# A change to a kernel

A Trainium2 kernel in raw Bass. Each change is traced through the code before it is run; then its result is given, and at the end why.

## The inputs

The reference program's inputs, by name, type and shape:

~~~text
x: float32 [16, 56, 128]
ctx_768: float32 [16, 1500, 96]
L0_xattn_w_qkv: float32 [128, 384]
L0_xattn_b_qkv: float32 [384]
L0_xattn_w_so: float32 [128, 128]
L0_xattn_b_so: float32 [128]
L0_xattn_w_q: float32 [128, 128]
L0_xattn_b_q: float32 [128]
L0_xattn_w_k: float32 [96, 128]
L0_xattn_b_k: float32 [128]
L0_xattn_w_v: float32 [96, 128]
L0_xattn_b_v: float32 [128]
L0_xattn_w_co: float32 [128, 128]
L0_xattn_b_co: float32 [128]
L0_xattn_w1: float32 [128, 512]
L0_xattn_b1: float32 [512]
L0_xattn_w2: float32 [512, 512]
L0_xattn_b2: float32 [512]
L0_xattn_w3: float32 [512, 128]
L0_xattn_b3: float32 [128]
L0_xattn_ln_g: float32 [128]
L0_xattn_ln_b: float32 [128]
L1_xattn_Wq: float32 [128, 1024]
L1_xattn_Wk: float32 [96, 1024]
L1_xattn_Wv: float32 [96, 1024]
L1_xattn_Wo: float32 [1024, 128]
L1_xattn_bo: float32 [128]
L1_xattn_gamma: float32 [128]
L1_xattn_beta: float32 [128]
~~~

## The kernel

This version passes the check below. Parts that the changes do not touch are left out, as marked.

~~~python
from contextlib import ExitStack
import numpy as np
import concourse.bass as bass
from concourse import mybir
from concourse.alu_op_type import AluOpType as ALU
ACT = mybir.ActivationFunctionType
AX = mybir.AxisListType
F32 = mybir.dt.float32
F16 = mybir.dt.float16
BF16 = mybir.dt.bfloat16
B, SQ, D = 16, 56, 128
SK, DC = 1500, 96
H = 16
DH0, DH1 = 8, 64
FF = 512
EPS = 1e-5
TOK = B * SQ
TP = 2 * SQ
NT = B // 2
HALF = TOK // 2
NQ = H * SQ
KC = 125
NC = SK // KC
SP = 500
NSP = SK // SP
G = 4
GH = H // G
PAIRS = H // 2
# ... lines 29 to 33 left out
C_ID, C_M4, C_MM0, C_MM1, C_M16, C_MV, C_END = 0, 128, 132, 140, 147, 163, 165
# ... lines 35 to 44 left out
def wait_for(eng, sem, count):
    if isinstance(count, int) and count <= 0:
        return
    eng.wait_ge(sem, count)
def spread(ap, dim, n):
    shape = list(ap.shape)
    return ap.unsqueeze(dim).broadcast_to(shape[:dim] + [n] + shape[dim:])
def over_pairs(eng, body, before=(), last=1):
    for i, par in before:
        body(i, par)
    for par in (0, 1):
        body(0, par)
    with eng.Fori(1, NT - last) as i:
        body(i, 0)
        body(i, 1)
    for i in range(NT - last, NT):
        body(i, 0)
        body(i, 1)
def inside(i, par, ahead):
    return not isinstance(i, int) or 0 <= 2 * i + par + ahead < B
def program(nc, table, x, ctx_768, w_qkv, b_qkv, w_so, b_so, w_q, b_q, w_k, b_k, w_v, b_v, w_co, b_co,
            w1, b1, w2, b2, w3, b3, ln_g, ln_b, Wq, Wk, Wv, Wo, bo, gamma, beta, out):
    with ExitStack() as ctx:
        def sb_in(stack, name, shape, dt=F32):
            return stack.enter_context(nc.sbuf_tensor(name, shape, dt))
        def sb(name, shape, dt=F32):
            return sb_in(ctx, name, shape, dt)
        def sem(name):
            return ctx.enter_context(nc.semaphore(name))
        PS = ctx.enter_context(nc.psum_tensor("PS", [128, 8, 512], F32))
        tab = sb("tab", [128, C_END])
        ident = tab[:, C_ID:C_M4]
        X = sb("X", [TP, NT, D])
        T128 = sb("T128", [128, TOK])
# ... lines 79 to 82 left out
        rows = sb("rows", [TP, 9, D])
        R_BV, R_SO, R_CO, R_B3, R_G, R_B, R_BO, R_GA, R_BE = range(9)
        wso = sb("wso", [D, D])
        wco = sb("wco", [D, D])
        w1s = sb("w1s", [D, FF])
        w2s = sb("w2s", [128, 4, FF])
        w3s = sb("w3s", [128, 4, D])
        b1s = sb("b1s", [128, 4])
        b2s = sb("b2s", [128, 4])
        wq3 = sb("wq3", [D, G, 3, 32])
        bq3 = sb("bq3", [96, G])
        wk = sb("wk", [DC + 1, D])
        wv = sb("wv", [DC + 1, D])
# ... lines 96 to 215 stand in the diff
        Xd = sb_in(selfa, "Xd", [D, 2, 2, 2, SQ])
        V2 = sb_in(selfa, "V2", [TP, 2, 2, D])
        Vbd = sb_in(selfa, "Vbd", [TP, 2, 2, PAIRS, 18])
        top = sb_in(selfa, "top", [128, 2, H])
        Sm = sb_in(selfa, "Sm", [128, 2, NQ])
        Pe = sb_in(selfa, "Pe", [128, 2, NQ])
# ... lines 222 to 233 stand in the diff
            with eng.Fori(1, NT // 2) as i:
                body(i * 2, 0, True, True)
# ... lines 236 to 241 stand in the diff
                    if not early:
                        return
                    wait_for(pool, s_scores, t)
# ... lines 245 to 250 left out
                    for j in range(2):
                        v = nc.gpsimd.tensor_tensor(
                            Vbd[:, slot, j, :, 0:16].rearrange("p a (b c) -> p a b c", b=2),
                            V2[:, slot, j].rearrange("p (a b c) -> p a b c", a=PAIRS, b=2),
                            spread(spread(tab[0:TP, C_MV:C_END], 1, PAIRS), 3, DH0), ALU.mult)
                    v.then_inc(s_vbd, 1)
# ... lines 257 to 263 stand in the diff
                        nc.scalar.copy(Qp[:, slot, :, 0:SQ], QT[:, bass.ds(t * 2, 2), :]).then_inc(s_staged, 1)
                        nc.scalar.copy(Xd[:, slot], spread(T128[:].rearrange("p (b q) -> p b q", b=B)[:, bass.ds(t * 2, 2), :], 2, 2)).then_inc(s_staged, 1)
                    if late:
# ... lines 267 to 277 left out
            def _(pe):
                def step(t, slot, early, late):
# ... lines 280 to 300 left out
                    if late:
# ... lines 302 to 308 left out
                        mm.then_inc(s_pv, 1)
                        pe.wait_ge(s_ao, t)
                        pe.transpose(PS[:, SB, 256:384], ao[:].rearrange("p a b c -> p (a b c)"), ident).then_inc(s_aoT, 1)
# ... lines 312 to 321 stand in the diff
                        wait_for(dve, s_vbd, t - 1)
                        nc.vector.tensor_tensor(V2[:, slot], PS[0:TP, 7, 0:2 * D].rearrange("p (j d) -> p j d", j=2),
                                                spread(rows[:, R_BV, :], 1, 2), ALU.add).then_inc(s_vkept, 1)
# ... lines 325 to 351 left out
        def row(k):
# ... lines 353 to 390 left out
        with nc.Block() as block:
            @block.tensor
            def _(pe):
                project_tiles(pe, att, wso[:], a_proj)
                pe.wait_ge(a_x, 1)
                turn_tiles(pe, X, a_turned, 0)
                pe.wait_ge(a_kept, 1)
                for g in range(G):
                    for half in range(2):
                        mm = pe.matmul(PS[0:96, 2 * g + half, 0:HALF], wq3[:, g].rearrange("p a b -> p (a b)"),
                                       T128[:, half * HALF:(half + 1) * HALF], start=True, stop=True)
                    mm.then_inc(a_q, 1)
            @block.vector
            def _(dve):
                dve.wait_ge(a_proj, 1)
                n = add_residual(dve, 0, R_SO, a_link)
                n = norm_vector(dve, n, X[:], X[:], R_G, R_B, a_link, a_var, a_root)
                nc.vector.tensor_copy(stat[:, 0, :], stat[:, 3, :]).then_inc(a_x, 1)
                dve.wait_ge(a_turned, 1)
                nc.vector.tensor_copy(T128[:].rearrange("p (h c) -> p h c", h=2), PS[:, 0:2, 0:HALF]).then_inc(a_kept, 1)
                for g in range(G):
                    dve.wait_ge(a_qkept, g + 1)
                    nc.vector.tensor_copy(Q16[:, g, :], Q32[:, g, :]).then_inc(a_qlink, 1)
                    dve.wait_ge(a_qlink, 2 * g + 1)
                    nc.vector.tensor_tensor(Q16[64:96, g, :], Q32[64:96, g, :], Q16[64:96, g, :], ALU.subtract).then_inc(a_qlink, 1)
            @block.scalar
            def _(act):
                norm_root(act, a_var, a_root)
                for g in range(G):
                    act.wait_ge(a_q, g + 1)
# ... lines 421 to 489 stand in the diff
                    b = i * 2 + par
                    if inside(i, par, 2):
                        wait_for(pool, s_filled, (b + 1) * 24)
# ... lines 493 to 510 left out
            def _(pe):
# ... lines 512 to 532 left out
                def score_piece(i, par, k):
                    slot, n = (par + 1) % 2, i * 2 + par + 1
                    p, part = PIECES[k]
                    if k == 0:
                        pe.wait_ge(qmx_laid, n + 1)
                    if p == 0:
                        pe.wait_ge(kst_in[part], n * 48 + 48)
# ... lines 540 to 563 stand in the diff
                        pe.wait_ge(k_split, k_before)
                    for k in range(4):
                        mm = pe.transpose(PS[0:TURN, WB, k * 128:(k + 1) * 128], Os[:, k * SQ:k * SQ + TURN], ident)
# ... lines 567 to 585 left out
                def turn_maximum(i, par):
                    n = i * 2 + par + 1
                    pe.wait_ge(m_ready, n + 1)
                    pe.wait_ge(v_kept, n * 3 + 3)
                    pe.matmul(PS[96:112, WB, 0:TP], mneg[:], ident[0:TP, 0:TP], start=True, stop=True).then_inc(m_turned, 1)
# ... lines 591 to 598 stand in the diff
                            scores_t(i, par, c)
# ... lines 600 to 608 stand in the diff
                            v_piece(i, par, V_AT[c])
                        if has_b and has_old and c == 8:
                            turn_attention(b - 1, b * 3 + 4 if has_1 else None)
                        for k in pieces[1:2]:
                            score_piece(i, par, k)
                        if has_b and c >= LAG0:
                            values(i, par, c - LAG0)
                        for k in pieces[2:]:
# ... lines 617 to 624 stand in the diff
            def _(act):
                def keep_output(n):
                    act.wait_ge(pv_done, n * NC + NC)
                    nc.scalar.copy(Os[:, 0:4 * SQ], PS[:, OB, 0:4 * SQ]).then_inc(o_kept, 1)
                def keep_attention(n):
                    act.wait_ge(an_turned, n + 1)
                    nc.scalar.copy(att[:].rearrange("p (b q) -> p b q", b=B)[:, bass.ds(n, 1), :],
                                   PS[:, WB, 0:SQ].unsqueeze(1)).then_inc(att_kept, 1)
# ... lines 633 to 640 stand in the diff
                        if has_b:
                            act.wait_ge(st_done, b * NC + c + 1)
                            wait_for(act, pv_done, b * NC + c - NPB + 1)
# ... lines 644 to 657 stand in the diff
                            k, slot = V_AT[c], (par + 1) % 2
                            act.wait_ge(v_made, b * 3 + 3 + k + 1)
# ... lines 660 to 680 stand in the diff
                    if k == 0:
                        wait_for(dve, m_link, n * 2)
                    p, part = PIECES[k]
                    nc.vector.tensor_reduce(m24[:, p, part:part + 1], PS[0:TP, 6 + k % 2, 0:SP], AX.X, ALU.max).then_inc(s_reduced, 1)
                def normalise(n):
# ... lines 686 to 690 left out
                    for j in range(2):
                        a = nc.vector.tensor_tensor(an[0:SQ, :, :, j, :], w[:, j::2, :, j * DH0:(j + 1) * DH0],
                                                    spread(rs[:, j::2, :], 3, DH0), ALU.mult)
                    a.then_inc(an_ready, 1)
# ... lines 695 to 710 stand in the diff
                        n, slot = b + 1, (par + 1) % 2
                        dve.wait_ge(s_reduced, n * 24 + 24)
# ... lines 713 to 718 left out
                        nc.vector.tensor_tensor(mneg[:, PAIRS:], mhigh[:], mtop[:], ALU.subtract).then_inc(m_ready, 1)
                        dve.wait_ge(m_turned, n + 1)
# ... lines 721 to 727 stand in the diff
        QK = late.enter_context(nc.sbuf_tensor("QK", [DC, 2, B, H, SQ], F16))
        ffn = ExitStack()
# ... lines 730 to 747 stand in the diff
                                       T128[:, half * HALF:(half + 1) * HALF], start=True, stop=True)
                    mm.then_inc(f1, 1)
# ... lines 750 to 757 left out
                for t in range(NT):
                    for k in range(4):
# ... lines 760 to 768 stand in the diff
                        wait_for(pe, g_low, n - 7)
                        pe.matmul(PS[0:DC, n % 8, 0:HALF], Wqk[:, h, :], T128[:, half * HALF:(half + 1) * HALF],
# ... lines 771 to 783 stand in the diff
                    nc.scalar.copy(QK[:, 0, 8 * (n % 2):8 * (n % 2) + 8, n // 2, :],
                                   PS[0:DC, n % 8, 0:HALF].rearrange("p (b q) -> p b q", b=8)).then_inc(g_high, 1)
            @block.vector
            def _(dve):
# ... lines 788 to 800 left out
                for n in range(2 * H):
                    dve.wait_ge(g_high, n + 1)
                    at = slice(8 * (n % 2), 8 * (n % 2) + 8)
# ... lines 804 to 839 left out
        with nc.Block() as block:
            @block.sync
            def _(sp):
                def load_queries(i, par):
                    slot, n = (par + 1) % 2, i * 2 + par + 1
                    wait_for(sp, n_st, (n - 1) * 2 * NC)
                    at = bass.ds(n, 1)
                    sp.dma_start(Qh[0:DC, slot].rearrange("p (h q) -> p h q", h=H).unsqueeze(1), QK[:, 0, at]).then_inc(n_q[slot], 16)
                    sp.dma_start(Ql[:, slot].rearrange("p (h q) -> p h q", h=H).unsqueeze(1), QK[:, 1, at]).then_inc(n_q[slot], 16)
                def load_context(i, par):
                    slot, n = par, i * 2 + par + 2
                    wait_for(sp, n_st, (n - 2) * 2 * NC + 2 * (LAG + 2))
                    sp.dma_start(d_cx[:, slot], ctx_768[n].rearrange("(p c) d -> p c d", c=NC)).then_inc(n_cx[slot], 16)
                def body(i, par):
# ... lines 854 to 867 left out
            def _(pool):
                def body(i, par):
# ... lines 870 to 881 left out
            def _(pe):
                def scores_t(i, par, c, half):
# ... lines 884 to 887 left out
                    at, cols = slice(c * KC, (c + 1) * KC), slice(half * HALF, (half + 1) * HALF)
# ... lines 889 to 892 left out
                def values(i, par, c, tiles):
# ... lines 894 to 902 left out
                    for t in tiles:
                        o = PS[:, O1 + t // 4, (t % 4) * ON:(t % 4) * ON + DC + 1]
                        cols = slice(t * 128, (t + 1) * 128)
# ... lines 906 to 921 left out
                def turn_context(i, par, k):
                    slot, pair, n = (par + 1) % 2, i + (par + 1) // 2, i * 2 + par + 1
                    if k == 0:
                        pe.wait_ge(n_cx[slot], pair * 16 + 16)
                        wait_for(pe, n_mlaid, n)
                    else:
                        pe.wait_ge(n_ctl, n * 3 + k)
                    for c in range(4):
                        mm = pe.transpose(PS[0:DC, W1, c * KC:(c + 1) * KC], d_cx[:, slot, 4 * k + c, :], ident[0:KC, 0:KC])
                    mm.then_inc(n_turned, 1)
# ... lines 932 to 1112 left out
~~~

## The check

Each version is built for the chip and then run in the instruction-level simulator with its race detector on. The run must end, and the outputs must be finite and agree with the reference within bounds. A version can fail by a data race, a semaphore race, a deadlock, NaN or inf, wrong values, a read of memory that it has not written, or a refusal by the build. The simulator fills memory that was never written with NaN and refuses most reads of bytes that still belong to an earlier tile.

## Change 1, to the kernel above

~~~diff
--- before.py
+++ after.py
@@ -96,120 +96,46 @@
         Q16 = sb("Q16", [96, G, TOK], F16)
         Wqk = sb("Wqk", [D, H, DC])
         Wvo = sb("Wvo", [DC, H, D])
+        cross = ExitStack()
+        NPB = 4
+        LAG0 = 2
+        TURN = 72
+        cx = sb_in(cross, "cx", [KC, 2, NC, DC])
+        cT = sb_in(cross, "cT", [DC + 1, 2, SK])
+        KH = sb_in(cross, "KH", [D, 2, SK], F16)
+        Kst = sb_in(cross, "Kst", [112, 2, G, SK], F16)
+        Qst = sb_in(cross, "Qst", [112, 2, G, GH * SQ], F16)
+        Qmx = sb_in(cross, "Qmx", [96, 2, G, GH * SQ], F16)
+        Vst = sb_in(cross, "Vst", [KC, 2, NC, PAIRS, 32])
+        Pb = sb_in(cross, "Pb", [KC, NPB, NQ])
+        m24 = sb_in(cross, "m24", [TP, PAIRS, NSP])
+        mtop = sb_in(cross, "mtop", [TP, PAIRS])
+        mhigh = sb_in(cross, "mhigh", [TP, PAIRS], F16)
+        mneg = sb_in(cross, "mneg", [TP, 2 * PAIRS])
+        Os = sb_in(cross, "Os", [128, 5 * SQ])
+        rs = sb_in(cross, "rs", [SQ, 4, 4])
+        an = sb_in(cross, "an", [TURN, 2, 4, 2, DH0])
+        cx_in = [sem("cx_in0"), sem("cx_in1")]
+        k_out, kst_in = sem("k_out"), [sem(f"kst_in{part}") for part in range(NSP)]
+        k_halves = nc.dram_tensor("k_halves", (2, D, 2, SK), F16, kind="Internal").ap()
+        ct_ones, v_zero, ones_set, zeros_set = sem("ct_ones"), sem("v_zero"), sem("ones_set"), sem("zeros_set")
+        ct_turned, ct_kept = sem("ct_turned"), sem("ct_kept")
+        k_made, k_high, k_split = sem("k_made"), sem("k_high"), sem("k_split")
+        v_made, v_kept, q_laid, qmx_laid = sem("v_made"), sem("v_kept"), sem("q_laid"), sem("qmx_laid")
+        s_filled, s_reduced = sem("s_filled"), sem("s_reduced")
+        m_link, m_ready, m_turned, m_laid = sem("m_link"), sem("m_ready"), sem("m_turned"), sem("m_laid")
+        st_done, exp_done, pv_done = sem("st_done"), sem("exp_done"), sem("pv_done")
+        o_kept, o_turned, r_ready, an_ready, an_turned, att_kept = (
+            sem("o_kept"), sem("o_turned"), sem("r_ready"), sem("an_ready"), sem("an_turned"), sem("att_kept"))
+        OB, WB = 4, 5
+        V_AT = {7: 0, 9: 1, 10: 2}
+        PIECES = [(p, part) for part in range(NSP) for p in range(PAIRS)]
+        BESIDE = [range(24 * min(c, 11) // 11, 24 * min(c + 1, 11) // 11) for c in range(NC + LAG0)]
         first = ctx.enter_context(ExitStack())
         wqkv = sb_in(first, "wqkv", [D, 3 * D])
         bqk = sb_in(first, "bqk", [D, 2])
         QT = sb_in(first, "QT", [D, B, SQ])
         KT = sb_in(first, "KT", [D, B, SQ])
-        setup = ExitStack()
-        Wqs = sb_in(setup, "Wqs", [D, H * DH1])
-        Wks = sb_in(setup, "Wks", [DC, H * DH1])
-        Wvs = sb_in(setup, "Wvs", [DC, H * DH1])
-        Wos = sb_in(setup, "Wos", [128, H // 2, D])
-        WqT = sb_in(setup, "WqT", [128, 8, D])
-        WkT = sb_in(setup, "WkT", [128, 8, DC])
-        WvT = sb_in(setup, "WvT", [128, 8, DC])
-        table_in, x_in, qkv_in, small_in = sem("table_in"), sem("x_in"), sem("qkv_in"), sem("small_in")
-        wq1_in, wk1_in, wv1_in, wo1_in, later_in = (
-            sem("wq1_in"), sem("wk1_in"), sem("wv1_in"), sem("wo1_in"), sem("later_in"))
-        x_turned, x_kept = sem("x_turned"), sem("x_kept")
-        wqT_made, wkT_made, wvT_made = sem("wqT_made"), sem("wkT_made"), sem("wvT_made")
-        wqT_kept, wkT_kept, wvT_kept = sem("wqT_kept"), sem("wkT_kept"), sem("wvT_kept")
-        qk_made, qk_kept = sem("qk_made"), sem("qk_kept")
-        wqk_made, wvo_made, wqk_kept, wvo_kept = sem("wqk_made"), sem("wvo_made"), sem("wqk_kept"), sem("wvo_kept")
-        with nc.Block() as block:
-            @block.sync
-            def _(sp):
-                sp.dma_start(tab[:], table).then_inc(table_in, 16)
-                sp.dma_start(X[:], x.rearrange("b q d -> (b q) d").rearrange("(t p) d -> p t d", p=TP)).then_inc(x_in, 16)
-                sp.dma_start(wqkv[:], w_qkv).then_inc(qkv_in, 16)
-                sp.dma_start(bqk[:], b_qkv[0:2 * D].rearrange("(s p) -> p s", p=D), allow_slow_non_contiguous=True).then_inc(qkv_in, 16)
-                sp.dma_start(Wqs[:], Wq).then_inc(wq1_in, 16)
-                sp.dma_start(Wks[:], Wk).then_inc(wk1_in, 16)
-                sp.dma_start(Wvs[:], Wv).then_inc(wv1_in, 16)
-                sp.dma_start(Wos[:], Wo.rearrange("(t p) d -> p t d", p=128)).then_inc(wo1_in, 16)
-            @block.gpsimd
-            def _(pool):
-                for k, row in enumerate((b_qkv[2 * D:3 * D], b_so, b_co, b3, ln_g, ln_b, bo, gamma, beta)):
-                    pool.dma_start(rows[:, k, :], row.partition_broadcast(TP)).then_inc(small_in, 16)
-                pool.dma_start(wso[:], w_so).then_inc(small_in, 16)
-                pool.dma_start(wco[:], w_co).then_inc(small_in, 16)
-                for rep in range(3):
-                    pool.dma_start(wq3[:, :, rep, :], w_q.rearrange("d (g r) -> d g r", g=G)).then_inc(small_in, 16)
-                    pool.dma_start(bq3[32 * rep:32 * rep + 32, :], b_q.rearrange("(g r) -> r g", g=G), allow_slow_non_contiguous=True).then_inc(small_in, 16)
-                pool.dma_start(wk[0:DC, :], w_k).then_inc(small_in, 16)
-                pool.dma_start(wk[DC:DC + 1, :], b_k.unsqueeze(0)).then_inc(small_in, 16)
-                pool.dma_start(wv[0:DC, :], w_v).then_inc(small_in, 16)
-                pool.dma_start(wv[DC:DC + 1, :], b_v.unsqueeze(0)).then_inc(small_in, 16)
-                pool.dma_start(w1s[:], w1).then_inc(later_in, 16)
-                pool.dma_start(w2s[:], w2.rearrange("(k p) n -> p k n", p=128)).then_inc(later_in, 16)
-                pool.dma_start(w3s[:], w3.rearrange("(k p) n -> p k n", p=128)).then_inc(later_in, 16)
-                pool.dma_start(b1s[:], b1.rearrange("(k p) -> p k", p=128), allow_slow_non_contiguous=True).then_inc(later_in, 16)
-                pool.dma_start(b2s[:], b2.rearrange("(k p) -> p k", p=128), allow_slow_non_contiguous=True).then_inc(later_in, 16)
-                pool.wait_ge(small_in, 16 * 21)
-                pool.wait_ge(later_in, 16 * 5)
-            @block.tensor
-            def _(pe):
-                pe.wait_ge(table_in, 16)
-                pe.wait_ge(x_in, 16)
-                for t in range(NT):
-                    mm = pe.transpose(PS[:, t // 4, (t % 4) * TP:(t % 4 + 1) * TP], X[:, t, :], ident[0:TP, 0:TP])
-                mm.then_inc(x_turned, 1)
-                for src, arrived, made, bank, rows_in in (
-                        (Wqs, wq1_in, wqT_made, 2, D), (Wks, wk1_in, wkT_made, 4, DC), (Wvs, wv1_in, wvT_made, 6, DC)):
-                    pe.wait_ge(arrived, 16)
-                    for t in range(8):
-                        mm = pe.transpose(PS[:, bank + t // 4, (t % 4) * rows_in:(t % 4 + 1) * rows_in],
-                                          src[:, t * 128:(t + 1) * 128], ident[0:rows_in, 0:rows_in])
-                    mm.then_inc(made, 1)
-                pe.wait_ge(qkv_in, 32)
-                pe.wait_ge(x_kept, 1)
-                pe.wait_ge(wqT_kept, 1)
-                for s in range(2):
-                    for half in range(2):
-                        mm = pe.matmul(PS[:, 2 * s + half, 0:HALF], wqkv[:, s * D:(s + 1) * D],
-                                       T128[:, half * HALF:(half + 1) * HALF], start=True, stop=True)
-                mm.then_inc(qk_made, 1)
-                pe.wait_ge(wkT_kept, 1)
-                pe.wait_ge(wvT_kept, 1)
-                for h in range(H):
-                    at = 64 * (h % 2)
-                    mm = pe.matmul(PS[:, 4 + 2 * (h % 2) + h // 8, (h // 2 % 4) * DC:(h // 2 % 4 + 1) * DC], WqT[at:at + 64, h // 2, :],
-                                   WkT[at:at + 64, h // 2, :], start=True, stop=True)
-                mm.then_inc(wqk_made, 1)
-                pe.wait_ge(wo1_in, 16)
-                pe.wait_ge(qk_kept, 2)
-                for h in range(H):
-                    at = 64 * (h % 2)
-                    mm = pe.matmul(PS[0:DC, 2 * (h % 2) + h // 8, (h // 2 % 4) * D:(h // 2 % 4 + 1) * D], WvT[at:at + 64, h // 2, :],
-                                   Wos[at:at + 64, h // 2, :], start=True, stop=True)
-                mm.then_inc(wvo_made, 1)
-            @block.vector
-            def _(dve):
-                dve.wait_ge(x_turned, 1)
-                nc.vector.tensor_copy(T128[:].rearrange("p (h c) -> p h c", h=2), PS[:, 0:2, 0:HALF]).then_inc(x_kept, 1)
-                dve.wait_ge(wkT_made, 1)
-                nc.vector.tensor_copy(WkT[:].rearrange("p (a b) c -> p a (b c)", a=2), PS[:, 4:6, 0:4 * DC]).then_inc(wkT_kept, 1)
-                dve.wait_ge(qk_made, 1)
-                nc.vector.tensor_scalar(QT[:].rearrange("p (h b) q -> p h (b q)", h=2), PS[:, 0:2, 0:HALF],
-                                        bqk[:, 0:1], None, ALU.add).then_inc(qk_kept, 1)
-                nc.vector.tensor_scalar(KT[:].rearrange("p (h b) q -> p h (b q)", h=2), PS[:, 2:4, 0:HALF],
-                                        bqk[:, 1:2], None, ALU.add).then_inc(qk_kept, 1)
-                dve.wait_ge(wvo_made, 1)
-                for j in range(2):
-                    nc.vector.tensor_copy(Wvo[:].rearrange("p (a b j) c -> p j a b c", a=2, j=2)[:, j],
-                                          PS[0:DC, 2 * j:2 * j + 2, 0:4 * D].rearrange("p a (b c) -> p a b c", b=4)).then_inc(wvo_kept, 1)
-            @block.scalar
-            def _(act):
-                act.wait_ge(wqT_made, 1)
-                nc.scalar.copy(WqT[:].rearrange("p (a b) c -> p a (b c)", a=2), PS[:, 2:4, 0:4 * D]).then_inc(wqT_kept, 1)
-                act.wait_ge(wvT_made, 1)
-                nc.scalar.copy(WvT[:].rearrange("p (a b) c -> p a (b c)", a=2), PS[:, 6:8, 0:4 * DC]).then_inc(wvT_kept, 1)
-                act.wait_ge(wqk_made, 1)
-                for j in range(2):
-                    nc.scalar.copy(Wqk[:].rearrange("p (a b j) c -> p j a b c", a=2, j=2)[:, j],
-                                   PS[:, 4 + 2 * j:6 + 2 * j, 0:4 * DC].rearrange("p a (b c) -> p a b c", b=4)).then_inc(wqk_kept, 1)
-        setup.close()
         selfa = ExitStack()
         Kbd = sb_in(selfa, "Kbd", [D, 2, H, SQ])
         Qp = sb_in(selfa, "Qp", [D, 2, 2, 64])
@@ -222,12 +148,132 @@
         PT = sb_in(selfa, "PT", [TP, PAIRS, 128])
         rsum = sb_in(selfa, "rsum", [128, PAIRS, 2])
         ao = sb_in(selfa, "ao", [128, PAIRS, 2, DH0])
-        s_zero, s_ones = sem("s_zero"), sem("s_ones")
+        s_ones = sem("s_ones")
         s_staged, s_kbd, s_vbd = sem("s_staged"), sem("s_kbd"), sem("s_vbd")
         s_v, s_vkept, s_scores = sem("s_v"), sem("s_vkept"), sem("s_scores")
         s_top, s_sm, s_exp, s_turned, s_pt = sem("s_top"), sem("s_sm"), sem("s_exp"), sem("s_turned"), sem("s_pt")
         s_pv, s_rsum, s_ao, s_aoT, s_att = sem("s_pv"), sem("s_rsum"), sem("s_ao"), sem("s_aoT"), sem("s_att")
         SB = 6
+        def load_context(sp, i, par, ahead):
+            slot, pair, n = (par + ahead) % 2, i + (par + ahead) // 2, i * 2 + par + ahead
+            wait_for(sp, ct_turned, (n - 1) * 3)
+            sp.dma_start(cx[:, slot], ctx_768[n].rearrange("(p c) d -> p c d", c=NC)).then_inc(cx_in[slot], 16)
+        def lay_keys(sp, i, par, ahead):
+            slot, n = (par + ahead) % 2, i * 2 + par + ahead
+            def lay(part):
+                cols = slice(part * SP, (part + 1) * SP)
+                for block_row, half in enumerate((0, 1, 0)):
+                    sp.dma_start(Kst[32 * block_row:32 * block_row + 32, slot, :, cols],
+                                 k_halves[slot, :, half, cols].rearrange("(g r) k -> r g k", g=G)).then_inc(kst_in[part], 16)
+            sp.wait_ge(k_split, n * 3 + 3)
+            sp.dma_start(k_halves[slot], KH[:]).then_inc(k_out, 16)
+            sp.wait_ge(k_out, n * 16 + 16)
+            lay(0)
+            for part in (1, 2):
+                wait_for(sp, st_done, (n - 2) * NC + (part + 1) * 4)
+                lay(part)
+        def turn_context(pe, i, par, k):
+            slot, pair, n = par, i + 1, i * 2 + par + 2
+            if k == 0:
+                pe.wait_ge(cx_in[slot], pair * 16 + 16)
+                wait_for(pe, k_split, n * 3)
+                wait_for(pe, m_laid, n - 1)
+            else:
+                pe.wait_ge(ct_kept, n * 3 + k)
+            for c in range(4):
+                mm = pe.transpose(PS[0:DC, WB, c * KC:(c + 1) * KC], cx[:, slot, 4 * k + c, :], ident[0:KC, 0:KC])
+            mm.then_inc(ct_turned, 1)
+        def k_piece(pe, i, par, k):
+            n = i * 2 + par + 2
+            if k == 0:
+                pe.wait_ge(ct_kept, n * 3 + 3)
+            else:
+                pe.wait_ge(k_split, n * 3 + k)
+            pe.matmul(PS[:, WB, 0:SP], wk[:], cT[:, par, k * SP:(k + 1) * SP], start=True, stop=True).then_inc(k_made, 1)
+        def keep_context(act, i, par, k):
+            act.wait_ge(ct_turned, i * 6 + par * 3 + 6 + k + 1)
+            nc.scalar.copy(cT[0:DC, par, k * SP:(k + 1) * SP], PS[0:DC, WB, 0:SP]).then_inc(ct_kept, 1)
+        def keep_keys(act, i, par, k):
+            n = i * 2 + par + 2
+            act.wait_ge(k_made, n * 3 + k + 1)
+            if k == 0:
+                wait_for(act, k_out, n * 16)
+            nc.scalar.copy(KH[:, 0, k * SP:(k + 1) * SP], PS[:, WB, 0:SP]).then_inc(k_high, 1)
+        def split_keys(dve, i, par, k):
+            n = i * 2 + par + 2
+            dve.wait_ge(k_high, n * 3 + k + 1)
+            nc.vector.tensor_tensor(KH[:, 1, k * SP:(k + 1) * SP], PS[:, WB, 0:SP],
+                                    KH[:, 0, k * SP:(k + 1) * SP], ALU.subtract).then_inc(k_split, 1)
+        table_in, x_in, qkv_in, bv_in, wk_in, later_in = (
+            sem("table_in"), sem("x_in"), sem("qkv_in"), sem("bv_in"), sem("wk_in"), sem("later_in"))
+        x_turned, x_kept, qk_made, qk_kept = sem("x_turned"), sem("x_kept"), sem("qk_made"), sem("qk_kept")
+        qp_zero = sem("qp_zero")
+        with nc.Block() as block:
+            @block.sync
+            def _(sp):
+                sp.dma_start(tab[:], table).then_inc(table_in, 16)
+                sp.dma_start(X[:], x.rearrange("b q d -> (b q) d").rearrange("(t p) d -> p t d", p=TP)).then_inc(x_in, 16)
+                load_context(sp, -1, 0, 2)
+                sp.dma_start(wqkv[:], w_qkv).then_inc(qkv_in, 16)
+                sp.dma_start(bqk[:], b_qkv[0:2 * D].rearrange("(s p) -> p s", p=D), allow_slow_non_contiguous=True).then_inc(qkv_in, 16)
+                sp.dma_start(wk[0:DC, :], w_k).then_inc(wk_in, 16)
+                sp.dma_start(wk[DC:DC + 1, :], b_k.unsqueeze(0)).then_inc(wk_in, 16)
+                sp.dma_start(rows[:, R_BV, :], b_qkv[2 * D:3 * D].partition_broadcast(TP)).then_inc(bv_in, 16)
+                load_context(sp, -1, 0, 3)
+                lay_keys(sp, -1, 0, 2)
+                sp.wait_ge(bv_in, 16)
+            @block.gpsimd
+            def _(pool):
+                nc.gpsimd.memset(Vst[:, :, :, :, 16:32], 0.0).then_inc(v_zero, 1)
+                pool.wait_ge(v_zero, 1)
+                nc.gpsimd.memset(Vst[:, :, :, :, 16:17], 1.0).then_inc(ones_set, 1)
+                pool.wait_ge(ones_set, 1)
+                nc.gpsimd.memset(Kst[96:112].bitcast(F32), float(np.array(0x3C003C00, np.uint32).view(np.float32))).then_inc(ones_set, 1)
+            @block.tensor
+            def _(pe):
+                pe.wait_ge(table_in, 16)
+                pe.wait_ge(x_in, 16)
+                for t in range(NT):
+                    mm = pe.transpose(PS[:, t // 4, (t % 4) * TP:(t % 4 + 1) * TP], X[:, t, :], ident[0:TP, 0:TP])
+                mm.then_inc(x_turned, 1)
+                turn_context(pe, -1, 0, 0)
+                pe.wait_ge(qkv_in, 32)
+                pe.wait_ge(x_kept, 1)
+                for s in range(2):
+                    for half in range(2):
+                        mm = pe.matmul(PS[:, 2 * s + half, 0:HALF], wqkv[:, s * D:(s + 1) * D],
+                                       T128[:, half * HALF:(half + 1) * HALF], start=True, stop=True)
+                    mm.then_inc(qk_made, 1)
+                    turn_context(pe, -1, 0, s + 1)
+                pe.wait_ge(wk_in, 32)
+                pe.wait_ge(ct_ones, 1)
+                for k in range(NSP):
+                    k_piece(pe, -1, 0, k)
+            @block.vector
+            def _(dve):
+                nc.vector.memset(Qp[:], 0.0).then_inc(qp_zero, 1)
+                nc.vector.memset(cT[DC:DC + 1], 1.0).then_inc(ct_ones, 1)
+                nc.vector.memset(Os[:, 4 * SQ:], 0.0).then_inc(zeros_set, 1)
+                nc.vector.memset(an[:], 0.0).then_inc(zeros_set, 1)
+                dve.wait_ge(x_turned, 1)
+                nc.vector.tensor_copy(T128[:].rearrange("p (h c) -> p h c", h=2), PS[:, 0:2, 0:HALF]).then_inc(x_kept, 1)
+                for slot in range(2):
+                    for j in range(2):
+                        nc.vector.tensor_copy(Vbd[:, slot, j, :, 16:18], spread(tab[0:TP, C_MV:C_END], 1, PAIRS)).then_inc(s_ones, 1)
+                for s, rows_of in enumerate((QT, KT)):
+                    dve.wait_ge(qk_made, s + 1)
+                    if s == 0:
+                        dve.wait_ge(qkv_in, 32)
+                    nc.vector.tensor_scalar(rows_of[:].rearrange("p (h b) q -> p h (b q)", h=2), PS[:, 2 * s:2 * s + 2, 0:HALF],
+                                            bqk[:, s:s + 1], None, ALU.add).then_inc(qk_kept, 1)
+                for k in range(NSP):
+                    split_keys(dve, -1, 0, k)
+            @block.scalar
+            def _(act):
+                for k in range(NSP):
+                    keep_context(act, -1, 0, k)
+                for k in range(NSP):
+                    keep_keys(act, -1, 0, k)
         def over_tiles(eng, body):
             body(0, 0, True, False)
             body(1, 1, True, True)
@@ -236,6 +282,23 @@
                 body(i * 2 + 1, 1, True, True)
             body(NT, 0, False, True)
         with nc.Block() as block:
+            @block.sync
+            def _(sp):
+                for k, row in ((R_SO, b_so), (R_CO, b_co), (R_B3, b3), (R_G, ln_g), (R_B, ln_b), (R_BO, bo), (R_GA, gamma), (R_BE, beta)):
+                    sp.dma_start(rows[:, k, :], row.partition_broadcast(TP)).then_inc(later_in, 16)
+                sp.dma_start(wso[:], w_so).then_inc(later_in, 16)
+                sp.dma_start(wco[:], w_co).then_inc(later_in, 16)
+                for rep in range(3):
+                    sp.dma_start(wq3[:, :, rep, :], w_q.rearrange("d (g r) -> d g r", g=G)).then_inc(later_in, 16)
+                    sp.dma_start(bq3[32 * rep:32 * rep + 32, :], b_q.rearrange("(g r) -> r g", g=G), allow_slow_non_contiguous=True).then_inc(later_in, 16)
+                sp.dma_start(wv[0:DC, :], w_v).then_inc(later_in, 16)
+                sp.dma_start(wv[DC:DC + 1, :], b_v.unsqueeze(0)).then_inc(later_in, 16)
+                sp.dma_start(w1s[:], w1).then_inc(later_in, 16)
+                sp.dma_start(w2s[:], w2.rearrange("(k p) n -> p k n", p=128)).then_inc(later_in, 16)
+                sp.dma_start(w3s[:], w3.rearrange("(k p) n -> p k n", p=128)).then_inc(later_in, 16)
+                sp.dma_start(b1s[:], b1.rearrange("(k p) -> p k", p=128), allow_slow_non_contiguous=True).then_inc(later_in, 16)
+                sp.dma_start(b2s[:], b2.rearrange("(k p) -> p k", p=128), allow_slow_non_contiguous=True).then_inc(later_in, 16)
+                sp.wait_ge(later_in, 16 * 23)
             @block.gpsimd
             def _(pool):
                 def step(t, slot, early, late):
@@ -257,7 +320,6 @@
                 over_tiles(pool, step)
             @block.scalar
             def _(act):
-                act.wait_ge(s_zero, 1)
                 def step(t, slot, early, late):
                     if early:
                         wait_for(act, s_scores, t - 1)
@@ -312,10 +374,6 @@
                 over_tiles(pe, step)
             @block.vector
             def _(dve):
-                nc.vector.memset(Qp[:], 0.0).then_inc(s_zero, 1)
-                for slot in range(2):
-                    for j in range(2):
-                        nc.vector.tensor_copy(Vbd[:, slot, j, :, 16:18], spread(tab[0:TP, C_MV:C_END], 1, PAIRS)).then_inc(s_ones, 1)
                 def step(t, slot, early, late):
                     if early:
                         dve.wait_ge(s_v, t + 1)
@@ -421,69 +479,15 @@
                     nc.scalar.activation(Q32[:, g, :].rearrange("p (h c) -> p h c", h=2), PS[0:96, 2 * g:2 * g + 2, 0:HALF],
                                          ACT.Identity, bias=bq3[:, g:g + 1]).then_inc(a_qkept, 1)
         qst.close()
-        cross = ExitStack()
-        NPB = 4
-        LAG0 = 2
-        TURN = 72
-        cx = sb_in(cross, "cx", [KC, 2, NC, DC])
-        cT = sb_in(cross, "cT", [DC + 1, 2, SK])
-        KH = sb_in(cross, "KH", [D, 2, SK], F16)
-        Kst = sb_in(cross, "Kst", [112, 2, G, SK], F16)
-        Qst = sb_in(cross, "Qst", [112, 2, G, GH * SQ], F16)
-        Qmx = sb_in(cross, "Qmx", [96, 2, G, GH * SQ], F16)
-        Vst = sb_in(cross, "Vst", [KC, 2, NC, PAIRS, 32])
-        Pb = sb_in(cross, "Pb", [KC, NPB, NQ])
-        m24 = sb_in(cross, "m24", [TP, PAIRS, NSP])
-        mtop = sb_in(cross, "mtop", [TP, PAIRS])
-        mhigh = sb_in(cross, "mhigh", [TP, PAIRS], F16)
-        mneg = sb_in(cross, "mneg", [TP, 2 * PAIRS])
-        Os = sb_in(cross, "Os", [128, 5 * SQ])
-        rs = sb_in(cross, "rs", [SQ, 4, 4])
-        an = sb_in(cross, "an", [TURN, 2, 4, 2, DH0])
-        cx_in = [sem("cx_in0"), sem("cx_in1")]
-        k_out, kst_in = sem("k_out"), [sem(f"kst_in{part}") for part in range(NSP)]
-        k_halves = nc.dram_tensor("k_halves", (2, D, 2, SK), F16, kind="Internal").ap()
-        ones_set = sem("ones_set")
-        ct_turned, ct_kept = sem("ct_turned"), sem("ct_kept")
-        k_made, k_high, k_split = sem("k_made"), sem("k_high"), sem("k_split")
-        v_made, v_kept, q_laid, qmx_laid = sem("v_made"), sem("v_kept"), sem("q_laid"), sem("qmx_laid")
-        s_filled, s_reduced = sem("s_filled"), sem("s_reduced")
-        m_link, m_ready, m_turned, m_laid = sem("m_link"), sem("m_ready"), sem("m_turned"), sem("m_laid")
-        st_done, exp_done, pv_done = sem("st_done"), sem("exp_done"), sem("pv_done")
-        o_kept, o_turned, r_ready, an_ready, an_turned, att_kept = (
-            sem("o_kept"), sem("o_turned"), sem("r_ready"), sem("an_ready"), sem("an_turned"), sem("att_kept"))
-        OB, WB = 4, 5
-        V_AT = {7: 0, 9: 1, 10: 2}
-        PIECES = [(p, part) for part in range(NSP) for p in range(PAIRS)]
-        BESIDE = [range(24 * min(c, 11) // 11, 24 * min(c + 1, 11) // 11) for c in range(NC + LAG0)]
         with nc.Block() as block:
             @block.sync
             def _(sp):
-                def load_context(i, par, ahead):
-                    slot, pair, n = (par + ahead) % 2, i + (par + ahead) // 2, i * 2 + par + ahead
-                    wait_for(sp, ct_turned, (n - 1) * 3)
-                    sp.dma_start(cx[:, slot], ctx_768[n].rearrange("(p c) d -> p c d", c=NC)).then_inc(cx_in[slot], 16)
-                def lay_keys(i, par, ahead):
-                    slot, n = (par + ahead) % 2, i * 2 + par + ahead
-                    def lay(part):
-                        cols = slice(part * SP, (part + 1) * SP)
-                        for block_row, half in enumerate((0, 1, 0)):
-                            sp.dma_start(Kst[32 * block_row:32 * block_row + 32, slot, :, cols],
-                                         k_halves[slot, :, half, cols].rearrange("(g r) k -> r g k", g=G)).then_inc(kst_in[part], 16)
-                    sp.wait_ge(k_split, n * 3 + 3)
-                    sp.dma_start(k_halves[slot], KH[:]).then_inc(k_out, 16)
-                    sp.wait_ge(k_out, n * 16 + 16)
-                    lay(0)
-                    for part in (1, 2):
-                        wait_for(sp, st_done, (n - 2) * NC + (part + 1) * 4)
-                        lay(part)
                 def body(i, par):
                     if inside(i, par, 3):
-                        load_context(i, par, 3)
+                        load_context(sp, i, par, 3)
                     if inside(i, par, 2):
-                        lay_keys(i, par, 2)
-                load_context(0, 0, 0)
-                over_pairs(sp, body, before=((-1, 0), (-1, 1)), last=2)
+                        lay_keys(sp, i, par, 2)
+                over_pairs(sp, body, before=((-1, 1),), last=2)
             @block.gpsimd
             def _(pool):
                 def body(i, par):
@@ -540,24 +544,6 @@
                     wait_for(pe, s_reduced, n * 24 + k - 1)
                     pe.matmul(PS[0:TP, 6 + k % 2, 0:SP], Qmx[:, slot, p // 2, (p % 2) * TP:(p % 2 + 1) * TP],
                               Kst[0:96, slot, p // 2, part * SP:(part + 1) * SP], start=True, stop=True).then_inc(s_filled, 1)
-                def turn_context(i, par, k):
-                    slot, pair, n = par, i + 1, i * 2 + par + 2
-                    if k == 0:
-                        pe.wait_ge(cx_in[slot], pair * 16 + 16)
-                        wait_for(pe, k_split, n * 3)
-                        wait_for(pe, m_laid, n - 1)
-                    else:
-                        pe.wait_ge(ct_kept, n * 3 + k)
-                    for c in range(4):
-                        mm = pe.transpose(PS[0:DC, WB, c * KC:(c + 1) * KC], cx[:, slot, 4 * k + c, :], ident[0:KC, 0:KC])
-                    mm.then_inc(ct_turned, 1)
-                def k_piece(i, par, k):
-                    n = i * 2 + par + 2
-                    if k == 0:
-                        pe.wait_ge(ct_kept, n * 3 + 3)
-                    else:
-                        pe.wait_ge(k_split, n * 3 + k)
-                    pe.matmul(PS[:, WB, 0:SP], wk[:], cT[:, par, k * SP:(k + 1) * SP], start=True, stop=True).then_inc(k_made, 1)
                 def turn_output(n, k_before):
                     pe.wait_ge(o_kept, n + 1)
                     if k_before is not None:
@@ -591,8 +577,6 @@
                 def body(i, par):
                     b = i * 2 + par
                     has_b, has_1, has_2, has_old = inside(i, par, 0), inside(i, par, 1), inside(i, par, 2), inside(i, par, -1)
-                    if isinstance(b, int) and b == -2:
-                        has_1 = False
                     for c in range(NC + LAG0):
                         pieces = list(BESIDE[c]) if has_1 else []
                         if has_b and c < NC:
@@ -600,9 +584,9 @@
                         for k in pieces[:1]:
                             score_piece(i, par, k)
                         if has_2 and c < 3:
-                            turn_context(i, par, c)
+                            turn_context(pe, i, par, c)
                         if has_2 and 3 <= c < 6:
-                            k_piece(i, par, c - 3)
+                            k_piece(pe, i, par, c - 3)
                         if has_b and has_old and c == 6:
                             turn_output(b - 1, b * 3 + 9 if has_2 else None)
                         if has_1 and c in V_AT:
@@ -617,8 +601,7 @@
                             score_piece(i, par, k)
                         if has_1 and c == NC:
                             turn_maximum(i, par)
-                pe.wait_ge(ones_set, 7)
-                over_pairs(pe, body, before=((-1, 0), (-1, 1)))
+                over_pairs(pe, body, before=((-1, 1),))
                 turn_output(B - 1, None)
                 turn_attention(B - 1, None)
             @block.scalar
@@ -633,8 +616,6 @@
                 def body(i, par):
                     b = i * 2 + par
                     has_b, has_1, has_2, has_old = inside(i, par, 0), inside(i, par, 1), inside(i, par, 2), inside(i, par, -1)
-                    if isinstance(b, int) and b == -2:
-                        has_1 = False
                     if has_b and has_old:
                         keep_output(b - 1)
                     for c in range(NC):
@@ -644,14 +625,9 @@
                             nc.scalar.activation(Pb[:, c % NPB].rearrange("p (h k) -> p h k", h=2),
                                                  PS[0:KC, 2 * (c % 2):2 * (c % 2) + 2, 0:HALF], ACT.Exp, scale=SCALE0).then_inc(exp_done, 1)
                         if has_2 and c < 3:
-                            act.wait_ge(ct_turned, b * 3 + 6 + c + 1)
-                            nc.scalar.copy(cT[0:DC, par, c * SP:(c + 1) * SP], PS[0:DC, WB, 0:SP]).then_inc(ct_kept, 1)
+                            keep_context(act, i, par, c)
                         if has_2 and 3 <= c < 6:
-                            k = c - 3
-                            act.wait_ge(k_made, b * 3 + 6 + k + 1)
-                            if k == 0:
-                                wait_for(act, k_out, b * 16 + 32)
-                            nc.scalar.copy(KH[:, 0, k * SP:(k + 1) * SP], PS[:, WB, 0:SP]).then_inc(k_high, 1)
+                            keep_keys(act, i, par, c - 3)
                         if has_b and has_old and c == 8:
                             keep_attention(b - 1)
                         if has_1 and c in V_AT:
@@ -660,21 +636,11 @@
                             wait_for(act, pv_done, b * NC)
                             nc.scalar.copy(Vst[:, slot, 4 * k:4 * k + 4, :, 0:16],
                                            PS[0:KC, WB, :].rearrange("p (c a d) -> p c a d", c=4, a=PAIRS)).then_inc(v_kept, 1)
-                act.wait_ge(ones_set, 7)
-                over_pairs(act, body, before=((-1, 0), (-1, 1)))
+                over_pairs(act, body, before=((-1, 1),))
                 keep_output(B - 1)
                 keep_attention(B - 1)
             @block.vector
             def _(dve):
-                nc.vector.memset(Vst[:], 0.0).then_inc(ones_set, 1)
-                dve.wait_ge(ones_set, 1)
-                for slot in range(2):
-                    nc.vector.memset(Vst[:, slot, :, :, 16:17], 1.0).then_inc(ones_set, 1)
-                nc.vector.memset(Kst[96:112], 1.0).then_inc(ones_set, 1)
-                nc.vector.memset(cT[DC:DC + 1], 1.0).then_inc(ones_set, 1)
-                nc.vector.memset(Os[:, 4 * SQ:], 0.0).then_inc(ones_set, 1)
-                nc.vector.memset(an[:], 0.0).then_inc(ones_set, 1)
-                dve.wait_ge(ones_set, 7)
                 def reduce_piece(i, par, k):
                     n = i * 2 + par + 1
                     dve.wait_ge(s_filled, n * 24 + k + 1)
@@ -695,16 +661,11 @@
                 def body(i, par):
                     b = i * 2 + par
                     has_b, has_1, has_2, has_old = inside(i, par, 0), inside(i, par, 1), inside(i, par, 2), inside(i, par, -1)
-                    if isinstance(b, int) and b == -2:
-                        has_1 = False
                     for c in range(NC):
                         for k in BESIDE[c] if has_1 else ():
                             reduce_piece(i, par, k)
                         if has_2 and 3 <= c < 6:
-                            k = c - 3
-                            dve.wait_ge(k_high, b * 3 + 6 + k + 1)
-                            nc.vector.tensor_tensor(KH[:, 1, k * SP:(k + 1) * SP], PS[:, WB, 0:SP],
-                                                    KH[:, 0, k * SP:(k + 1) * SP], ALU.subtract).then_inc(k_split, 1)
+                            split_keys(dve, i, par, c - 3)
                         if has_b and has_old and c == 6:
                             normalise(b - 1)
                     if has_1:
@@ -721,7 +682,7 @@
                         nc.vector.tensor_tensor(Qst[96:112, slot].rearrange("p g (j q) -> p (g j) q", j=2),
                                                 spread(PS[96:112, WB, 0:TP], 1, PAIRS),
                                                 spread(tab[96:112, C_MM0:C_MM1], 2, TP), ALU.mult).then_inc(m_laid, 1)
-                over_pairs(dve, body, before=((-1, 0), (-1, 1)))
+                over_pairs(dve, body, before=((-1, 1),))
                 normalise(B - 1)
         cross.close()
         late = ExitStack()
@@ -730,18 +691,45 @@
         h1 = sb_in(ffn, "h1", [128, 4, TOK])
         h2 = sb_in(ffn, "h2", [128, 4, TOK])
         Hn = sb_in(ffn, "Hn", [TP, NT, D])
+        Wqs = sb_in(ffn, "Wqs", [D, H * DH1])
+        Wks = sb_in(ffn, "Wks", [DC, H * DH1])
+        Wvs = sb_in(ffn, "Wvs", [DC, H * DH1])
+        Wos = sb_in(ffn, "Wos", [128, H // 2, D])
+        WqT = sb_in(ffn, "WqT", [128, 8, D])
+        WkT = sb_in(ffn, "WkT", [128, 8, DC])
+        WvT = sb_in(ffn, "WvT", [128, 8, DC])
+        wq1_in, wk1_in, wv1_in, wo1_in = sem("wq1_in"), sem("wk1_in"), sem("wv1_in"), sem("wo1_in")
+        wqT_made, wkT_made, wvT_made = sem("wqT_made"), sem("wkT_made"), sem("wvT_made")
+        wqT_kept, wkT_kept, wvT_kept = sem("wqT_kept"), sem("wkT_kept"), sem("wvT_kept")
+        wqk_made, wvo_made, wqk_kept, wvo_kept = sem("wqk_made"), sem("wvo_made"), sem("wqk_kept"), sem("wvo_kept")
         c_proj, c_link, c_var, c_root, c_x, c_turned, c_kept = (
             sem("c_proj"), sem("c_link"), sem("c_var"), sem("c_root"), sem("c_x"), sem("c_turned"), sem("c_kept"))
         f1, f1_kept, f2, f2_kept, f3, d_var, d_root, e_var, e_root, e_x, e_turned, e_kept = (
             sem(n) for n in ("f1", "f1_kept", "f2", "f2_kept", "f3", "d_var", "d_root", "e_var", "e_root", "e_x", "e_turned", "e_kept"))
         g_made, g_high, g_low = sem("g_made"), sem("g_high"), sem("g_low")
         with nc.Block() as block:
+            @block.sync
+            def _(sp):
+                sp.dma_start(Wqs[:], Wq).then_inc(wq1_in, 16)
+                sp.dma_start(Wks[:], Wk).then_inc(wk1_in, 16)
+                sp.dma_start(Wvs[:], Wv).then_inc(wv1_in, 16)
+                sp.dma_start(Wos[:], Wo.rearrange("(t p) d -> p t d", p=128)).then_inc(wo1_in, 16)
             @block.tensor
             def _(pe):
                 project_tiles(pe, att, wco[:], c_proj)
+                for src, arrived, made, bank, rows_in in (
+                        (Wqs, wq1_in, wqT_made, 2, D), (Wks, wk1_in, wkT_made, 4, DC), (Wvs, wv1_in, wvT_made, 6, DC)):
+                    pe.wait_ge(arrived, 16)
+                    for t in range(8):
+                        mm = pe.transpose(PS[:, bank + t // 4, (t % 4) * rows_in:(t % 4 + 1) * rows_in],
+                                          src[:, t * 128:(t + 1) * 128], ident[0:rows_in, 0:rows_in])
+                    mm.then_inc(made, 1)
                 pe.wait_ge(c_x, 1)
                 turn_tiles(pe, X, c_turned, 0)
                 pe.wait_ge(c_kept, 1)
+                pe.wait_ge(wqT_kept, 1)
+                pe.wait_ge(wkT_kept, 1)
+                pe.wait_ge(wvT_kept, 1)
                 for m in range(4):
                     for half in range(2):
                         mm = pe.matmul(PS[:, 2 * m + half, 0:HALF], w1s[:, m * 128:(m + 1) * 128],
@@ -760,9 +748,22 @@
                         mm = pe.matmul(PS[0:TP, t // 4, (t % 4) * D:(t % 4 + 1) * D], h2[:, k, t * TP:(t + 1) * TP],
                                        w3s[:, k, :], start=(k == 0), stop=(k == 3))
                 mm.then_inc(f3, 1)
+                for h in range(H):
+                    at = 64 * (h % 2)
+                    mm = pe.matmul(PS[:, 4 + 2 * (h % 2) + h // 8, (h // 2 % 4) * DC:(h // 2 % 4 + 1) * DC], WqT[at:at + 64, h // 2, :],
+                                   WkT[at:at + 64, h // 2, :], start=True, stop=True)
+                mm.then_inc(wqk_made, 1)
+                pe.wait_ge(wo1_in, 16)
+                pe.wait_ge(wqk_kept, 2)
+                for h in range(H):
+                    at = 64 * (h % 2)
+                    mm = pe.matmul(PS[0:DC, 4 + 2 * (h % 2) + h // 8, (h // 2 % 4) * D:(h // 2 % 4 + 1) * D], WvT[at:at + 64, h // 2, :],
+                                   Wos[at:at + 64, h // 2, :], start=True, stop=True)
+                mm.then_inc(wvo_made, 1)
                 pe.wait_ge(e_x, 1)
                 turn_tiles(pe, Hn, e_turned, 0)
                 pe.wait_ge(e_kept, 1)
+                pe.wait_ge(wvo_kept, 2)
                 for h in range(H):
                     for half in range(2):
                         n = 2 * h + half
@@ -771,13 +772,24 @@
                                   start=True, stop=True).then_inc(g_made, 1)
             @block.scalar
             def _(act):
+                for made, kept, out_, bank, rows_in in ((wqT_made, wqT_kept, WqT, 2, D), (wkT_made, wkT_kept, WkT, 4, DC), (wvT_made, wvT_kept, WvT, 6, DC)):
+                    act.wait_ge(made, 1)
+                    nc.scalar.copy(out_[:].rearrange("p (a b) c -> p a (b c)", a=2), PS[:, bank:bank + 2, 0:4 * rows_in]).then_inc(kept, 1)
                 norm_root(act, c_var, c_root)
                 for hidden, bias, made, kept in ((h1, b1s, f1, f1_kept), (h2, b2s, f2, f2_kept)):
                     for m in range(4):
                         act.wait_ge(made, m + 1)
                         nc.scalar.activation(hidden[:, m, :].rearrange("p (h c) -> p h c", h=2), PS[:, 2 * m:2 * m + 2, 0:HALF],
                                              ACT.Relu, bias=bias[:, m:m + 1]).then_inc(kept, 1)
+                act.wait_ge(wqk_made, 1)
+                for j in range(2):
+                    nc.scalar.copy(Wqk[:].rearrange("p (a b j) c -> p j a b c", a=2, j=2)[:, j],
+                                   PS[:, 4 + 2 * j:6 + 2 * j, 0:4 * DC].rearrange("p a (b c) -> p a b c", b=4)).then_inc(wqk_kept, 1)
                 norm_root(act, d_var, d_root)
+                act.wait_ge(wvo_made, 1)
+                for j in range(2):
+                    nc.scalar.copy(Wvo[:].rearrange("p (a b j) c -> p j a b c", a=2, j=2)[:, j],
+                                   PS[0:DC, 4 + 2 * j:6 + 2 * j, 0:4 * D].rearrange("p a (b c) -> p a b c", b=4)).then_inc(wvo_kept, 1)
                 norm_root(act, e_var, e_root)
                 for n in range(2 * H):
                     act.wait_ge(g_made, n + 1)
~~~

### Trace

1. Hunks in order.
- a. `cross` buffers and semaphores move ahead of `first`; new `ct_ones`, `v_zero`, `zeros_set`; `setup` and the first block are removed.
- b. `s_zero` goes. Five helpers are hoisted. A new first block does batch n = 0 in bank `WB` = 5, Q/K in banks 0–3, and the memsets; new `bv_in`, `wk_in`, `qp_zero`.
- c. The self-attention block gets weight loads on `later_in`.
- d, e. The `s_zero` wait, the `Qp` memset and the `Vbd` copies leave that block.
- f–n. The cross block drops trip (-1, 0) on SP, PE, ACT and DVE, the `ones_set` 7 waits and the memsets.
- o–q. `Wqs`…`WvT`, `Wqk` and `Wvo` are made in the FFN block, banks 2–7 and 4–7.

2. Does SBUF fit with `cross`, `first` and `selfa` live together? Bytes per partition:
- printed persistent tiles 50,372;
- `cross` 99,200 (`Vst` 24,576, `Kst` 24,000, `Pb` 14,336, `cT` 12,000, `cx` 9,216, `KH` 6,000, `Qst` and `Qmx` 7,168, small 1,904);
- `first` 8,712; `selfa` 33,472.

The total is 191,756. The Trainium skill, "SBUF — State Buffer", gives about 208 KiB usable, which leaves about 21,000 for the four lines 79–82, left out. FFN phase: 50,372 + `QK` 57,344 + `h1`, `h2`, `Hn` 32,768 + new tiles 26,624 = 167,108. The lines that close `selfa` and `first` are left out.

3. First block, n = 0 (i = -1, par = 0).
- `load_context(sp, -1, 0, 2)`: slot 0, wait -3 skipped, `cx_in[0]` reaches 16. Ahead 3: slot 1, n = 1, wait 0 skipped.
- `turn_context` k = 0: pair 0, waits `cx_in[0]` 16. k = 1, 2 wait `ct_kept` 1, 2.
- `keep_context` waits `ct_turned` -6+6+k+1 = 1, 2, 3.
- `k_piece` waits `ct_kept` 3, then `k_split` 1, 2; before it stand `wk_in` 32 (two DMAs) and `ct_ones` 1 (row 96 of `cT`).
- `keep_keys` waits `k_made` 1..3, `split_keys` waits `k_high` 1..3.

Can two engines meet in bank 5? The chain is PE write, ACT read, DVE read, next PE write, each link a wait above, so no. DVE reaches `split_keys` after `qk_made` 2, which PE raises before `k_piece`; no cycle.

4. Banks 0–3. The Q matmuls overwrite banks 0–1 after `x_kept`. DVE reads 0–1 after `qk_made` 1 while PE writes 5, then 2–3. DVE reads 2–3 after `qk_made` 2 while PE writes 5. `bqk` is read after `dve.wait_ge(qkv_in, 32)`, the full count of both DMAs. The moved `Vbd` copies read `tab` after `x_turned`, which PE raises behind `table_in` 16. Neighbouring DVE instructions write different tiles.

5. GpSimd memsets. `Vst[..., 16:32]` and column 16 overlap; `pool.wait_ge(v_zero, 1)` separates them. The second `ones_set` increment follows the wait for 1, so that wait has one possible source. `Kst[96:112].bitcast(F32)`: rows of 1,500 fp16 are 750 words, `cx`, `cT` and `KH` before it are multiples of 4 bytes, and 0x3C003C00 is fp16 1.0 twice. The DMAs write partitions 0–95 only. All operands are in SBUF. `Vst[..., 0:16]` is no longer zeroed: the ACT copy writes chunks `4 * k:4 * k + 4`, k = 0..2, all pairs, so all 12 chunks of slot `(par + 1) % 2` one batch ahead; the wait inside `values` is left out and untouched.

6. Among the removed waits: `s_zero`, three `ones_set` 7 waits, `small_in`, `later_in` 80. Apart from the one on row 96 of `cT`, which `k_piece` reads in the same block behind `ct_ones`, the memsets now sit one to three blocks before their readers, so they rest on the block boundary ordering engine work. The printed code shows that ordering: `Q16` is last written by DVE at the end of block three, on `a_qlink`, and no printed wait in the cross block names it. DMA counts: 8 rows + 2 + 6 + 2 + 5 = 23, matching `16 * 23`. Only `R_BV` is printed as read during that block, and `sp.wait_ge(bv_in, 16)` ends the first block.

7. DMAs left open by the first block: `cx[:, 1]` and nine `Kst` loads. Trip (-1, 1) waits `cx_in[1]` at pair 0, 16, and `score_piece` n = 0 waits `kst_in[part]` 48. Can the n = 1 loads fill the count 48 of `kst_in[2]`, waited only at k = 16? They issue after `k_out` 32. The Trainium skill, "DMA: Bandwidth & Descriptors", states that each engine's semaphore write lands after every earlier write of that engine, and a 128-partition transfer such as `KH` uses all 16; the n = 0 loads were issued three blocks earlier on the same queue. So they have landed first. What a block end does with open DMAs, the Trainium skill does not say.

8. Cross-block counts on entry: `ct_turned`, `ct_kept`, `k_made`, `k_high`, `k_split` = 3, `k_out` = 16.
- n = 1: `turn_context` waits `k_split` 3; `keep_context` waits -6+3+6+k+1 = 4..6; `keep_keys` waits `k_out` 16. SP reloads slot 0 (n = 2) after `ct_turned` 3.
- Middle, i = 3, par = 0, b = 6: `keep_context` 18+6+k+1 equals the old `b * 3 + 6 + c + 1`; `n * 16` = 128 equals `b * 16 + 32`.
- Last, n = 15 (b = 13): `k_high` 46..48 in both forms.

The removed `b == -2` test concerns a trip that no longer runs on PE, ACT and DVE.

9. FFN block, transposes. They write banks 2–7 after `project_tiles`, whose banks are left out; `f3` uses 0–1 for the same [TP, NT, D] layout. ACT copies each pair after its `made`. The `f1` matmuls into banks 0–7 wait all three `kept`. ACT's copies precede `norm_root` and depend only on PE and DMA, and PE reaches them before `c_x`; no cycle.

10. `Wqk` matmuls write banks 4–7, last read by ACT's `h2` activations m = 2, 3. `f3` reads `h2[:, k]` for k = 0..3 from t = 0 with no wait inside the loop; its wait is in lines 750–757, left out, and must cover `f2_kept` 4 for `h2[:, 3]`. The `Wqk` matmuls come later on PE. Row tiles: h = 0 bank 4, h = 1 bank 6, h = 8 bank 5, h = 15 bank 7. Rows 0 use banks 4–5 and rows 64 use 6–7, as the Trainium skill, "PSUM — Partial Sum Buffer", requires of different row tiles.

11. `Wvo` matmuls wait `wqk_kept` 2 and `wo1_in` 16; four outputs of 128 columns fill 512. The copy reads `4 + 2 * j:6 + 2 * j`, matching writes at 4 + 2(h%2) + h//8. The `g` matmuls into `n % 8` wait `wvo_kept` 2, and read `Wqk` after the earlier `wqk_kept` 2. ACT order is `wqk`, d, `wvo`, e; `wvo_made` needs nothing from d or e, and `e_x` comes after. No cycle.

12. Weighing. No printed line gives a certain fault. Open points are the unseen closes and tiles of step 2, four more semaphores, and DMAs spanning blocks. The riskiest new access is the `Wvo` matmul overwriting banks 4–7 while ACT may still copy `Wqk`; `pe.wait_ge(wqk_kept, 2)` closes it. The version is expected to pass.

Verdict before the run: it passes the check (chance of passing: 72 in 100).

### Result

The version passed the check.

## Why change 1 passed

A near version failed with a data race:

~~~text
RaceCondition: Serialization hazard (Pool instruction with Q7 core 6 writing SBUF partitions 96-111 then Pool instruction with Q7 core 0 writing SBUF partitions 96-111): the earlier instruction is Pool instruction #6 and engine Pool is only synchronized with Pool instructions through #5 when the current instruction issues; two Q7 cores both reading, or both writing, the same 16 SBUF partitions at the same time can corrupt data and hang the Pool engine (seen on trn2 hardware). Make the Pool engine wait for the earlier instruction's completion before it issues the current one.
Earlier instruction:
[cut]
~~~

From that version to this one:

~~~diff
--- before.py
+++ after.py
@@ -228,4 +228,5 @@
                 pool.wait_ge(v_zero, 1)
                 nc.gpsimd.memset(Vst[:, :, :, :, 16:17], 1.0).then_inc(ones_set, 1)
+                pool.wait_ge(ones_set, 1)
                 nc.gpsimd.memset(Kst[96:112].bitcast(F32), float(np.array(0x3C003C00, np.uint32).view(np.float32))).then_inc(ones_set, 1)
             @block.tensor
~~~

The version holds because every moved piece keeps its order: the n = 0 chain through bank `WB`, the `wqk_kept` and `wvo_kept` waits on banks 4–7, and the waits between the three new Pool memsets.

The easiest place to break was the last memset. `nc.gpsimd.memset(Vst[:, :, :, :, 16:17], 1.0)` starts at partition 0 and covers `KC` = 125 partitions, so Q7 core 6 writes partitions 96–111. `nc.gpsimd.memset(Kst[96:112].bitcast(F32), ...)` starts at partition 96. Cores count from the operand's start partition, so core 0 writes the same 16 partitions. The tiles differ and no byte is shared.

The rule comes from the message: two Q7 cores both writing, or both reading, the same 16 SBUF partitions at once can corrupt data and hang the Pool engine on trn2. Consecutive Pool instructions are no barrier between the cores.

The near version lacked `pool.wait_ge(ones_set, 1)`. The message names core 6 and then core 0 on partitions 96–111, which matches these two memsets. With the wait, the `Kst` memset issues only after the `Vst` memset has completed. The passing kernel had these memsets on VectorE, where no Q7 cores are involved.

The trace in hindsight. Steps 1 and 4 hold false words, neither bearing on the result. Step 1 says "Five helpers are hoisted", but seven stand there: `load_context`, `lay_keys`, `turn_context` and `k_piece` are moved, and `keep_context`, `keep_keys` and `split_keys` are new. Its hunk letters also fall one short: the diff has 18 hunks, ten of them in the cross part. Step 4 says "Neighbouring DVE instructions write different tiles", but the four `Vbd` copies in a row write one tile, in disjoint slices. No step reached the deciding hazard: step 5 named "the wait for 1" only as having one possible source, and checked overlap only between the two `Vst` memsets. It never set the `Vst` and `Kst` memsets against each other by partition and core. Step 12 ranked the `Wvo` matmul as riskiest; `wqk_kept` does close it. Steps 2, 5, 9 and 10 rested on left-out lines, and step 6 on an inferred block-boundary order. For the build and the simulator, the pass settles the space, the four added semaphores and the DMAs left open across blocks. On a chip these are not run.

To carry over. When work moves onto GpSimd, compare Pool instructions that have no covering wait or drain between them by the partitions they cover and the partition they start at, not only by tile. Where, within one block, the partition ranges overlap and both instructions read or both write, different start partitions can put different Q7 cores on the same 16 partitions, and then a wait that covers the earlier instruction, or an explicit drain, must stand between them.
